# A change to a kernel

A Trainium2 kernel in raw Bass. Each change is traced through the code before it is run; then its result is given, and at the end why.

## The inputs

From the reference program:

~~~python
kernel_name = 'mk_seq_postln_d1_jaxref_r8_7ab0b0'
_drawn_inputs = setup_inputs
def setup_inputs(seed: int=0):
    np.random.seed(seed)
    _w = jnp.asarray
    def _L0_attn_setup():
        import jax, jax.numpy as jnp
        import numpy as np
        import math
        HIDDEN = 128
        HEADS = 16
        HEAD = HIDDEN // HEADS
        B, N = (2, 256)
        NEG_INF = -10000.0
        key = jax.random.key(seed)
        k1, k2, k3, k4, k5 = jax.random.split(key, 5)
        s = 1.0 / math.sqrt(HIDDEN)
        return {'encodings': jax.random.normal(k1, (B, N, HIDDEN), dtype=jnp.float32), 'attn_w': jax.random.uniform(k2, (3 * HIDDEN, HIDDEN), minval=-s, maxval=s, dtype=jnp.float32), 'attn_b': jax.random.uniform(k3, (3 * HIDDEN,), minval=-s, maxval=s, dtype=jnp.float32), 'out_w': jax.random.uniform(k4, (HIDDEN, HIDDEN), minval=-s, maxval=s, dtype=jnp.float32), 'out_b': jax.random.uniform(k5, (HIDDEN,), minval=-s, maxval=s, dtype=jnp.float32)}
    _L0_attn_in = _L0_attn_setup()
    def _L0_ffn_setup():
        import jax, jax.numpy as jnp
        import numpy as np
        INT8_MAX = 127.0
        def _absmax_scale(x, axes):
            amax = jnp.max(jnp.abs(x), axis=axes, keepdims=True)
            return jnp.maximum(amax, 1e-12) / INT8_MAX
        key = jax.random.key(seed)
        k1, k2 = jax.random.split(key)
        lhs = jax.random.normal(k1, (4, 1024, 128), dtype=jnp.float32)
        rhs = jax.random.normal(k2, (128, 128), dtype=jnp.float32)
        return {'lhs': lhs, 'rhs': rhs}
    _L0_ffn_in = _L0_ffn_setup()
    _d = {'L0_attn_encodings': _L0_attn_in['encodings'], 'L0_attn_attn_w': _L0_attn_in['attn_w'], 'L0_attn_attn_b': _L0_attn_in['attn_b'], 'L0_attn_out_w': _L0_attn_in['out_w'], 'L0_attn_out_b': _L0_attn_in['out_b'], 'L0_ffn_rhs': _L0_ffn_in['rhs']}
    _x0 = _d['L0_attn_encodings']
    _d['L0_attn_encodings'] = jax.random.normal(jax.random.fold_in(jax.random.key(seed), 1), (16, 256, 128), dtype=_x0.dtype)
    del _x0
    return _d
def setup_inputs(seed=0):
    import zlib
    import numpy as np
    out = dict(_drawn_inputs(seed))
    spreads = {}
    factors = {}
    for name, (base, spread) in spreads.items():
        noise = np.random.default_rng([zlib.crc32(name.encode()), seed]).standard_normal(out[name].shape)
        drawn = base * np.exp(spread * noise) if base else spread * noise
        out[name] = jnp.asarray(drawn.astype(out[name].dtype))
    for name, factor in factors.items():
        out[name] = (out[name] * factor).astype(out[name].dtype)
    return out
~~~

## The kernel

This version passes the check below. Parts that the changes do not touch are left out, as marked.

~~~python
import concourse.bass as bass
from concourse import mybir
from contextlib import ExitStack
F32 = mybir.dt.float32
BF16 = mybir.dt.bfloat16
ACT = mybir.ActivationFunctionType
ALU = mybir.AluOpType
AX = mybir.AxisListType
NBATCH, TOK, DIM = 16, 256, 128
HEADS, HD = 16, 8
PAIRS = HEADS // 2
TILES = TOK // 128
KB = 64
PARTS = 3
PRODUCTS = ((0, 0), (2, 0), (0, 1), (0, 2), (1, 0), (1, 1))
NPROD, ROWS = len(PRODUCTS), 2 * HD
FIRST_LOADS, READS, WRITES = 3 * NPROD, NPROD, 2 * PARTS
K_PLANE = ROWS * PAIRS * 2 * TOK
LAST_ROW, SHIFT_ROW = NPROD * ROWS, 124
DEPTH = SHIFT_ROW + 4
FIRST_WARM, SECOND_WARM = 4, 8
QK_RING, XT_RING, RING = 4, 4, 3
SCALE = float(HD) ** -0.5
MASKED = -1e30
MAGIC = 12582912.0
INT8_MAX = 127.0
EPS = 1e-5
FULL, ENDS, THIRD = 0, 1, 2
UNITS = [(kind, 4 * g + o) for g in range(2) for kind, o in ((FULL, 0), (FULL, 2), (ENDS, 0), (ENDS, 2), (THIRD, 0))]
NU = len(UNITS)
LEAD = 6
def pieces(u):
    kind, p0 = UNITS[u]
    if kind == FULL:
        return [(p0 + j, 0, TOK * j) for j in range(2)]
    if kind == ENDS:
        return [(p0 + j, blk, TOK * j + at) for j in range(2) for blk, at in ((1, 0), (3, 3 * KB))]
    return [(p0 + j, 2, 2 * KB * j) for j in range(4)]
PV_GROUPS = [(u, u + 1) for u in range(0, NU, 2)]
NPV = len(PV_GROUPS)
PV_OF_UNIT = {u: n for n, us in enumerate(PV_GROUPS) for u in us}
ACT_BANKS, DVE_BANKS = 4, 3
ACT_EXTRAS = {1: [("v", 1), ("zq", -3)], 3: [("q", 4)], 5: [("k", 4)], 7: [("heads", -1)]}
DVE_EXTRAS = {4: [("ffn", -3)], 5: [("pv", -1), ("shift", 1)], 9: [("out", -1)]}
def real(b):
    return 0 <= b < NBATCH
def every_phase():
    return range(-4, NBATCH + 3)
def phases(phase, before={}):
    for b in every_phase():
        if b in before:
            before[b]()
        phase(b)
def max_unit(b, u):
    ahead, unit = divmod(u + LEAD, NU)
    return b + 1 + ahead, unit
def ring_places(unit_of, extras):
    names = []
    for b in every_phase():
        for u in range(NU):
            names.append(unit_of(b, u))
            names += [(what, b + ahead) for what, ahead in extras.get(u, ())]
    return {name: place for place, name in enumerate(n for n in names if real(n[1]))}
ACT_AT = ring_places(lambda b, u: ("exp", b, u), ACT_EXTRAS)
DVE_AT = ring_places(lambda b, u: ("max", *max_unit(b, u)), DVE_EXTRAS)
def build_program(nc, x, xt, wqkv_t, bqkv, wo_t, bo, rhs_t, out):
    ctx = ExitStack()
    with ctx:
        def sb(name, shape, dt=F32):
            return ctx.enter_context(nc.sbuf_tensor(name, shape, dt))
        def ps(name, shape, dt=F32):
            return ctx.enter_context(nc.psum_tensor(name, shape, dt))
        def sem(name):
            return ctx.enter_context(nc.semaphore(name))
# ... lines 75 to 94 left out
        warm = sb("warm", [128, 512], BF16)
        table_taken = sb("table_taken", [128, 1])
        shift_on = sb("shift_on", [128, 2, TOK], BF16)
# ... lines 98 to 100 left out
        qk_rest = sb("qk_rest", [128, 2, TOK])
        qk_parts = [sb(f"qk_parts{i}", [128, PARTS, 2, TOK], BF16) for i in range(2)]
        part = [[qk_parts[i][:, n, :, :] for n in range(PARTS)] for i in range(2)]
        q_move = [sb(f"q_move{i}", [128, PAIRS, TOK], BF16) for i in range(QK_RING)]
        k_stat = [sb(f"k_stat{i}", [128, PAIRS, 2, TOK], BF16) for i in range(QK_RING)]
        v_stat = [sb(f"v_stat{i}", [128, 4, PAIRS, 32]) for i in range(RING)]
        part_max = sb("part_max", [128, 3, PAIRS, 10])
# ... lines 108 to 112 left out
        heads = sb("heads", [128, TILES, DIM])
# ... lines 114 to 123 left out
        stats = [sb(f"stats{n}", [128, TILES, 6]) for n in range(2)]
        moments = [sb(f"moments{n}", [128, TILES, 2]) for n in range(2)]
        rstd = [sb(f"rstd{n}", [128, 3, TILES]) for n in range(2)]
        q_image = [nc.dram_tensor(f"q_image{i}", (PARTS, ROWS, PAIRS * TOK), BF16, kind="Internal").ap()
                   for i in range(QK_RING)]
        k_image = [nc.dram_tensor(f"k_image{i}", (PARTS * K_PLANE + 2 * TOK,), BF16, kind="Internal").ap()
                   for i in range(QK_RING)]
# ... lines 131 to 137 left out
        pool_setup = sem("pool_setup")
        dve_setup = sem("dve_setup")
        pe_setup = sem("pe_setup")
        rows_set = sem("rows_set")
# ... lines 142 to 145 left out
        k0_cast = sem("k0_cast")
        first_loaded = sem("first_loaded")
        warm_zeroed = sem("warm_zeroed")
        warmed = sem("warmed")
        ones_loaded = sem("ones_loaded")
        rows_copied = [sem(f"rows_copied{i}") for i in range(QK_RING)]
        x_loaded = [sem(f"x_loaded{i}") for i in range(RING)]
        xt_loaded = [sem(f"xt_loaded{i}") for i in range(XT_RING)]
        image_written = [sem(f"image_written{i}") for i in range(QK_RING)]
        image_zeroed = [sem(f"image_zeroed{i}") for i in range(QK_RING)]
        qk_loaded = [sem(f"qk_loaded{i}") for i in range(QK_RING)]
# ... lines 157 to 159 left out
        act_emptied = sem("act_emptied")
# ... lines 161 to 163 left out
        def signal(name, n=1):
            s = sem(name)
            per[name] = n
            return name, s
# ... lines 168 to 172 left out
        qk_split = sem("qk_split")
# ... lines 174 to 183 left out
        o_made = signal("o_made", 2)
        def wait(eng, sig, b, n=None):
            if real(b):
                eng.wait_ge(sig[1], per[sig[0]] * b + (per[sig[0]] if n is None else n))
        def wait_ring(eng, sems, b, each, n=1):
            if real(b):
                eng.wait_ge(sems[b % len(sems)], 16 * (each * (b // len(sems)) + n))
        def split_of(b):
            return first_split if b == 0 else qk_split
        def wait_split(eng, b, n):
            if real(b):
                eng.wait_ge(split_of(b), n + 4 * max(b - 1, 0))
        def wait_written(eng, b):
            if real(b) and b > 0:
                eng.wait_ge(image_written[b % QK_RING], 16 * WRITES * (b // QK_RING + (b % QK_RING > 0)))
        def wait_loaded(eng, b):
            if b == 0:
                eng.wait_ge(first_loaded, 16 * FIRST_LOADS)
            elif real(b):
                eng.wait_ge(qk_loaded[b % QK_RING], 16 * READS * (b // QK_RING + (b % QK_RING > 0)))
        def place_first(eng, product, heads):
            q_part, k_part = PRODUCTS[product]
            row = ROWS * product
            if heads is None:
                eng.dma_start(q_move[0][row:row + ROWS, :, :], qk_parts[0][:, q_part, 0, :]).then_inc(first_loaded, 16)
                return
            for s in heads:
                eng.dma_start(k_stat[0][row + HD * s:row + HD * s + HD, :, s, :],
                              qk_parts[0][64 * s:64 * s + 64, k_part, 1, :]).then_inc(first_loaded, 16)
        def wait_place(eng, semaphore, at, name):
            if real(name[1]):
                eng.wait_ge(semaphore, at[name] + 1)
        POOL_FIRST = 13
        DVE_SETUP = 10
        block = ctx.enter_context(nc.Block())
        @block.sync
        def _(sp):
            def zero_image(i):
                whole = k_image[i][0:PARTS * K_PLANE].rearrange("(r a q) -> r a q", r=128, q=512)
                sp.dma_start(whole, warm[:, :].unsqueeze(1).to_broadcast([128, PARTS * K_PLANE // (128 * 512), 512])).then_inc(image_zeroed[i], 16)
            sp.dma_start(xt_in[0][:, :], xt[0]).then_inc(xt_loaded[0], 16)
            sp.dma_start(bias[:, :], bqkv.rearrange("(p x) w -> x p w", p=PAIRS)).then_inc(bias_in, 16)
            sp.dma_start(xt_in[1][:, :], xt[1]).then_inc(xt_loaded[1], 16)
            sp.wait_ge(warm_zeroed, 1)
            zero_image(1)
            sp.dma_start(wo[:, :], wo_t).then_inc(wo_in, 16)
            sp.dma_start(bo_all[:, :], bo.rearrange("(a n) -> a n", a=1).to_broadcast([128, DIM])).then_inc(wo_in, 16)
            sp.dma_start(bias_in_order[:, :], bqkv).then_inc(bias2_in, 16)
            sp.dma_start(rhst[:, :], rhs_t).then_inc(rhs_in, 16)
            for b in range(2, XT_RING):
                sp.dma_start(xt_in[b][:, :], xt[b]).then_inc(xt_loaded[b], 16)
            def load_xt(b):
                if not real(b) or b < XT_RING:
                    return
                wait_place(sp, act_emptied, ACT_AT, ("v", b - XT_RING))
                sp.dma_start(xt_in[b % XT_RING][:, :], xt[b]).then_inc(xt_loaded[b % XT_RING], 16)
            def load_x(b):
                if not real(b):
                    return
                wait(sp, xb_made, b - RING)
                sp.dma_start(x_in[b % RING][:, :, :],
                             x[b].rearrange("(t p) d -> p t d", p=128)).then_inc(x_loaded[b % RING], 16)
            def write_image(b, n):
                if not real(b) or b == 0:
                    return
                if n == 0:
                    wait_split(sp, b, 1)
                    wait_loaded(sp, b - QK_RING)
                    if b <= QK_RING:
                        sp.wait_ge(image_zeroed[b % QK_RING], 16)
                else:
                    wait_split(sp, b, 2 + n)
                k = k_image[b % QK_RING][n * K_PLANE:(n + 1) * K_PLANE + 2 * TOK].rearrange("(s e) -> s e", s=2)
                k = k[:, 0:K_PLANE // 2].rearrange("s (x q) -> s x q", q=2 * TOK)[:, :, 0:TOK]
                sp.dma_start(q_image[b % QK_RING][n].rearrange("x (p q) -> (x p) q", p=PAIRS),
                             qk_parts[b % 2][:, n, 0, :]).then_inc(image_written[b % QK_RING], 16)
                sp.dma_start(k, qk_parts[b % 2][:, n, 1, :]).then_inc(image_written[b % QK_RING], 16)
            def two_of(planes, parts):
                a, b = parts
                if a == b:
                    return planes[a].unsqueeze(0).to_broadcast([2, ROWS, planes.shape[-1]])
                return planes[a:b + 1:b - a]
            def read_image(b):
                if not real(b) or b == 0:
                    return
                wait_written(sp, b)
                wait_place(sp, act_filled, ACT_AT, ("exp", b - QK_RING, NU - 1))
                slot = b % QK_RING
                k = k_image[slot][0:PARTS * K_PLANE].rearrange("(n x q) -> n x q", n=PARTS, x=ROWS)
                for product in range(0, NPROD, 2):
                    rows = slice(ROWS * product, ROWS * (product + 2))
                    q_two, k_two = zip(*PRODUCTS[product:product + 2])
                    sp.dma_start(q_move[slot][rows, :, :], two_of(q_image[slot], q_two)).then_inc(qk_loaded[slot], 16)
                    sp.dma_start(k_stat[slot][rows, :, :, :], two_of(k, k_two)).then_inc(qk_loaded[slot], 16)
            def load_shift(b):
                if not real(b):
                    return
                wait_place(sp, dve_emptied, DVE_AT, ("shift", b))
                wait_place(sp, act_filled, ACT_AT, ("exp", b - QK_RING, NU - 1))
                for part in range(2):
                    row = SHIFT_ROW + 2 * part
                    sp.dma_start(q_move[b % QK_RING][row:row + 2, :, :].rearrange("s p (c q) -> s (p c) q", q=32),
                                 shift[:, part, :]).then_inc(shift_loaded, 16)
            def store(b):
                if not real(b):
                    return
                wait(sp, o_made, b)
                sp.dma_start(out[b].rearrange("(t p) d -> p t d", p=128), o[:, :, :]).then_inc(stored, 16)
            def set_shift_rows():
                sp.wait_ge(pool_setup, POOL_FIRST)
                sp.wait_ge(rows_set, 1)
                sp.dma_start(k_stat[0][SHIFT_ROW:DEPTH, :, :, :],
                             shift_on[SHIFT_ROW:DEPTH, :, :].unsqueeze(1).to_broadcast([4, PAIRS, 2, TOK])).then_inc(ones_loaded, 16)
            def copy_rows(i):
                if i == 1:
                    sp.wait_ge(ones_loaded, 16)
                sp.dma_start(q_move[i][LAST_ROW:SHIFT_ROW, :, :], q_move[0][LAST_ROW:SHIFT_ROW, :, :]).then_inc(rows_copied[i], 16)
                sp.dma_start(k_stat[i][LAST_ROW:DEPTH, :, :, :], k_stat[0][LAST_ROW:DEPTH, :, :, :]).then_inc(rows_copied[i], 16)
            def place_first_queries():
                sp.wait_ge(pool_setup, 1)
                sp.wait_ge(q0_cast, 1)
                for product in (0, 2, 3):
                    place_first(sp, product, None)
                wait_split(sp, 0, 3)
                for product in (4, 5):
                    place_first(sp, product, None)
                wait_split(sp, 0, 4)
                place_first(sp, 1, None)
                sp.wait_ge(rows_set, 1)
                place_first(sp, 3, range(2))
            def phase(b):
                if b == -3:
                    place_first_queries()
                    set_shift_rows()
                    zero_image(2)
                    zero_image(3)
                if b == -1:
                    load_shift(0)
                write_image(b + 3, 2)
                load_xt(b + 5)
                read_image(b + 3)
                if b in (-2, -1, 0):
                    copy_rows(b + 3)
                if b >= 0:
                    load_shift(b + 1)
                load_x(b)
                write_image(b + 4, 0)
                write_image(b + 4, 1)
                if b == -1:
                    zero_image(0)
                store(b - 3)
# ... lines 335 to 337 left out
        def _(pool):
            done = [0]
            def step(ins):
                done[0] += 1
                ins.then_inc(pool_setup, 1)
                pool.wait_ge(pool_setup, done[0])
            step(pool.memset(q_move[0][:, :, :].bitcast(F32), 0.0))
            step(pool.memset(ident[:, :], 0.0))
            step(pool.memset(identb[:, :], 0.0))
            step(pool.memset(causal[:, :], MASKED))
# ... lines 348 to 357 left out
            for row in (SHIFT_ROW, SHIFT_ROW + 2):
                step(pool.affine_select(out=shift_on[:, :, :], in_=shift_on[:, :, :], compare_op=ALU.not_equal, fill=1.0,
                                        base=-row, pattern=[[-1, 2], [0, TOK]], channel_multiplier=1))
            assert done[0] == POOL_FIRST, done[0]
            def split(b, last):
                if not real(b) or b == 0:
                    return
                first, second, third = part[b % 2]
                if not last:
                    wait_place(pool, act_emptied, ACT_AT, ("k", b))
                    wait_written(pool, b - 2)
                    if b == 2:
                        wait_loaded(pool, 0)
                    pool.tensor_copy(first, qk_f[:, :, :]).then_inc(split_of(b), 1)
                    wait_split(pool, b, 1)
                    wait_split(pool, b - 1, 4)
                    pool.tensor_tensor(qk_rest[:, :, :], qk_f[:, :, :], first,
                                       ALU.subtract).then_inc(split_of(b), 1)
                else:
                    wait_split(pool, b, 3)
                    pool.tensor_tensor(third, qk_rest[:, :, :], second,
                                       ALU.subtract).then_inc(split_of(b), 1)
            def add_bias(b):
                if not real(b):
                    return
                wait_ring(pool, x_loaded, b, 1)
                wait_place(pool, dve_emptied, DVE_AT, ("out", b - 1))
                pool.tensor_tensor(xb[:, :, :], x_in[b % RING][:, :, :],
                                   bo_sum[:, :].unsqueeze(1).to_broadcast([128, TILES, DIM]),
                                   ALU.add).then_inc(xb_made[1], 1)
            def norm_factors(b, n, have, made):
                if not real(b):
                    return
                t, m = rstd[n], moments[n]
                wait(pool, have, b)
                pool.tensor_scalar(t[:, 0, :], m[:, :, 1], EPS, 1.0, ALU.add, ALU.mult).then_inc(made[1], 1)
                wait(pool, made, b, 1)
                pool.tensor_tensor(t[:, 0, :], t[:, 0, :], minus_half[:, :], ALU.pow).then_inc(made[1], 1)
                wait(pool, made, b, 2)
                pool.tensor_tensor(t[:, 1, :], m[:, :, 0], t[:, 0, :], ALU.mult).then_inc(made[1], 1)
                wait(pool, made, b, 3)
                pool.tensor_scalar(t[:, 1, :], t[:, 1, :], -1.0, 0.0, ALU.mult, ALU.add).then_inc(made[1], 1)
            def add_residual(b):
                if not real(b):
                    return
                wait_place(pool, dve_emptied, DVE_AT, ("ffn", b))
                wait(pool, o_made, b - 1)
                pool.tensor_tensor(r[:, :, :], ffn[:, :, :], z[b % RING][:, :, :], ALU.add).then_inc(r_made[1], 1)
            def norm2(b):
                if not real(b):
                    return
                wait(pool, rstd2_made, b)
                if real(b - 1):
                    pool.wait_ge(stored, 16 * b)
                for t in range(TILES):
                    pool.tensor_scalar(o[:, t, :], r[:, t, :], rstd[1][:, 0, t:t + 1], rstd[1][:, 1, t:t + 1],
                                       ALU.mult, ALU.add).then_inc(o_made[1], 1)
            def sum_stands():
                pool.wait_ge(dve_setup, DVE_SETUP)
            def phase(b):
                split(b + 3, True)
                norm_factors(b - 2, 0, y_stats, rstd_made)
                add_bias(b - 1)
                add_residual(b - 3)
                split(b + 4, False)
                norm_factors(b - 3, 1, r_stats, rstd2_made)
                norm2(b - 3)
            phases(phase, {1: sum_stands})
        @block.scalar
        def _(act):
            def exponentials(b, u):
                if not real(b):
                    return
                at = ACT_AT["exp", b, u]
                wait(act, pv_done, b - 1, PV_OF_UNIT[u] + 1)
                act.wait_ge(act_filled, at + 1)
                act.activation(probs[u][:, :], act_bank[at % ACT_BANKS][:, :], ACT.Exp,
                               scale=SCALE).then_inc(act_emptied, 1)
            def qk_from_psum(b, w):
# ... lines 437 to 443 left out
                if w == 1:
                    src, dst = src.rearrange("c (b k) -> c b k", b=4), dst.rearrange("c (k b) -> c b k", b=4)
                act.activation(dst, src, ACT.Identity, bias=bias[:, w:w + 1]).then_inc(act_emptied, 1)
            def v_from_psum(b):
                if not real(b):
# ... lines 449 to 457 left out
            def pv_from_psum(b):
                if not real(b):
                    return
                wait(act, pv_done, b)
                wait_place(act, dve_filled, DVE_AT, ("pv", b - 1))
                act.activation(heads_t[:, :, :], pv_bank[:, :, :], ACT.Copy).then_inc(pv_out[1], 1)
            def heads_from_psum(b):
                if not real(b):
                    return
                at = ACT_AT["heads", b]
                wait_place(act, dve_filled, DVE_AT, ("out", b - 1))
                act.wait_ge(act_filled, at + 1)
                act.activation(heads_d[:, :], act_bank[at % ACT_BANKS][:, 0:TOK], ACT.Copy).then_inc(act_emptied, 1)
# ... lines 471 to 478 left out
            def round_z(b):
                if not real(b):
                    return
                wait(act, zscale_made, b)
                wait_place(act, act_filled, ACT_AT, ("zq", b - 1))
                for t in range(TILES):
                    act.activation(zq[:, t, :], z[b % RING][:, t, :], ACT.Copy, bias=MAGIC,
                                   scale=zscale[:, 2, t:t + 1]).then_inc(zq_made[1], 1)
# ... lines 487 to 492 left out
                act.activation(zq_t[:, :], act_bank[at % ACT_BANKS][:, 0:TOK], ACT.Copy,
                               bias=-MAGIC).then_inc(act_emptied, 1)
            def zeros(out, cols):
                src = warm[:, :].bitcast(F32).unsqueeze(1).to_broadcast([128, cols // 256, 256])
                return act.activation(out.rearrange("r (a c) -> r a c", c=256), src, ACT.Copy)
            def first_qk():
                at = ACT_AT["q", 0]
                act.wait_ge(act_filled, at + 1)
                q = act_bank[at % ACT_BANKS][:, 0:TOK]
                act.activation(part[0][0][:, 0, :], q, ACT.Identity, bias=bias[:, 0:1]).then_inc(q0_cast, 1)
                act.activation(qk_f[:, 0, :], q, ACT.Identity, bias=bias[:, 0:1]).then_inc(act_emptied, 1)
                act.wait_ge(rows_set, 1)
                act.wait_ge(k0_cast, 1)
                for product in (0, 1, 4):
                    place_first(act, product, range(2))
                wait_split(act, 0, 3)
                for product in (2, 5):
                    place_first(act, product, range(2))
                wait_split(act, 0, 1)
                zeros(v_stat[0][:, :, :, :].rearrange("r b p i -> r (b p i)"), 1024).then_inc(act_emptied, 1)
            def later_rows():
                for i in range(1, RING):
                    last = zeros(v_stat[i][:, :, :, :].rearrange("r b p i -> r (b p i)"), 1024)
                last.then_inc(act_setup, 1)
                act.wait_ge(act_setup, 1)
                for i in range(RING):
                    for s in range(2):
                        half = slice(64 * s, 64 * s + 64)
                        at = 16 * s + HD
                        act.activation(v_stat[i][half, :, :, at:at + 1],
                                       warm[half, 0:32].rearrange("r (b p i) -> r b p i", b=4, i=1), ACT.Copy, bias=1.0)
            act.dma_start(wqkv[:, :, :], wqkv_t).then_inc(w_in, 16)
            act.wait_ge(warm_zeroed, 1)
            act.activation(table_taken[:, :], warm[:, 0:1], ACT.Exp).then_inc(warmed, 1)
            act.wait_ge(w_in, 16)
            act.activation(wqk[:, 0, :].rearrange("c (x p) -> c x p", p=PAIRS),
                           wqkv[:, 0, :].rearrange("c (p x) -> c x p", p=PAIRS), ACT.Copy).then_inc(wqk_ordered, 1)
            act.wait_ge(bias_in, 16)
            first_qk()
            def phase(b):
                for u in range(NU):
                    exponentials(b, u)
                    if u == 1:
                        pv_from_psum(b - 1)
                        v_from_psum(b + 1)
                        zq_from_psum(b - 3)
                    if u == 3 and b > -4:
                        qk_from_psum(b + 4, 0)
                    if u == 4:
                        norm1(b - 2)
                    if u == 5 and b > -4:
                        qk_from_psum(b + 4, 1)
                    if u == 7:
                        heads_from_psum(b - 1)
                    if u == 8:
                        round_z(b - 2)
            phases(phase, {-1: later_rows})
        @block.vector
        def _(dve):
            def step(ins, n):
                ins.then_inc(dve_setup, 1)
                dve.wait_ge(dve_setup, n)
            dve.memset(warm[:, :].bitcast(F32), 0.0).then_inc(warm_zeroed, 1)
            dve.memset(k_stat[0][:, :, :, :].bitcast(F32), 0.0).then_inc(rows_set, 1)
            dve.memset(part_max[:, :, :, :], MASKED).then_inc(rows_set, 1)
            dve.wait_ge(rows_set, 2)
            dve.wait_ge(w_in, 16)
            dve.tensor_copy(wqk[:, 1, :].rearrange("c (x p) -> c x p", p=PAIRS),
                            wqkv[:, 1, :].rearrange("c (p x) -> c x p", p=PAIRS)).then_inc(wqk_ordered, 1)
            def rhs_scales():
                dve.wait_ge(pool_setup, 10)
                dve.wait_ge(bias2_in, 16)
                step(dve.tensor_scalar(bv_all[:, :], ones[:, :], bias_in_order[:, 2:3], None, ALU.mult), 1)
# ... lines 566 to 569 left out
            def set_up():
                step(dve.tensor_scalar(rhs_int[:, :], rhst[:, :], rcol[:, 2:3], MAGIC, ALU.mult, ALU.add), 5)
                step(dve.tensor_scalar(rhs_tq[:, :], rhs_int[:, :], MAGIC, None, ALU.subtract), 6)
                step(dve.tensor_scalar(rhs_diag[:, :], ident[:, :], rcol[:, 1:2], None, ALU.mult), 7)
            def set_up_sums():
                dve.wait_ge(pe_setup, 2)
                dve.wait_ge(wo_in, 32)
                step(dve.tensor_tensor(bo_sum[:, :], pv_bank[:, 0, 0:DIM], bo_all[:, :], ALU.add), 8)
                step(dve.tensor_copy(rhs_scale[:, :], pv_bank[:, 0, DIM:2 * DIM]), 9)
                dve.wait_ge(pe_setup, 3)
                dve.tensor_copy(rhs_q[:, :], pv_bank[:, 1, 0:64].bitcast(BF16)).then_inc(dve_setup, 1)
# ... lines 581 to 603 left out
            def second_part(b):
                if real(b):
                    wait_split(dve, b, 2)
                    dve.tensor_copy(part[b % 2][1], qk_rest[:, :, :]).then_inc(split_of(b), 1)
# ... lines 608 to 697 left out
            def phase(b):
                if b == -3:
                    second_part(1)
                for u in range(NU):
                    maxima(*max_unit(b, u))
                    if u == 1:
                        first_sum(b - 2, 2)
                    if u == 3:
                        join_maxima(b + 1)
                    if u == 4:
                        scale_ffn(b - 3)
                    if u == 5:
                        normalise(b - 1, 0)
                        make_shift(b + 1, 0)
                        normalise(b - 1, 1)
                        make_shift(b + 1, 1)
                        make_shift(b + 1, 2)
                        if b == -1:
                            rhs_scales()
                            set_up()
                    if u == 6:
                        scales(b - 2, 0)
                        second_stats(b - 3, 0)
                    if u == 7:
                        scales(b - 2, 1)
                        second_stats(b - 3, 1)
                        scales(b - 2, 2)
                    if u == 8 and b > -3:
                        second_part(b + 4)
                    if u == 9:
                        first_sum(b - 1, 0)
                        first_sum(b - 1, 1)
                        if b == -1:
                            set_up_sums()
            def split_first():
                at = ACT_AT["k", 0]
                dve.wait_ge(bias_in, 16)
                dve.wait_ge(act_filled, at + 1)
                k = act_bank[at % ACT_BANKS][:, 0:TOK].rearrange("c (b k) -> c b k", b=4)
                k_first = part[0][0][:, 1, :].rearrange("c (k b) -> c b k", b=4)
                k_rest = qk_rest[:, 1, :].rearrange("c (k b) -> c b k", b=4)
                dve.tensor_scalar(k_first, k, bias[:, 1:2], None, ALU.add).then_inc(k0_cast, 1)
                dve.wait_ge(k0_cast, 1)
                dve.scalar_tensor_tensor(out=k_rest, in0=k, scalar=bias[:, 1:2], in1=k_first, op0=ALU.add,
                                         op1=ALU.subtract).then_inc(first_split, 1)
                wait_place(dve, act_emptied, ACT_AT, ("q", 0))
                dve.tensor_tensor(qk_rest[:, 0, :], qk_f[:, 0, :], part[0][0][:, 0, :],
                                  ALU.subtract).then_inc(first_split, 1)
                second_part(0)
                wait_split(dve, 0, 3)
                dve.tensor_tensor(part[0][2], qk_rest[:, :, :], part[0][1],
                                  ALU.subtract).then_inc(first_split, 1)
            split_first()
            phases(phase)
        @block.tensor
        def _(pe):
            def act_ring(name):
                at = ACT_AT[name]
                if at >= ACT_BANKS:
                    pe.wait_ge(act_emptied, at + 1 - ACT_BANKS)
                return act_bank[at % ACT_BANKS]
            def dve_ring(name):
                at = DVE_AT[name]
                if at >= DVE_BANKS:
                    pe.wait_ge(dve_emptied, at + 1 - DVE_BANKS)
                return dve_bank[at % DVE_BANKS]
            def scores(b, u, bank, rows):
                kind, p0 = UNITS[u]
                for p, blk, at in pieces(u):
                    keys = k_stat[b % QK_RING][0:rows, p, :, :].rearrange("r s (k b) -> r (s k) b", b=4)[:, :, blk]
                    pe.matmul(bank[:, at:at + TOK - blk * KB], keys, q_move[b % QK_RING][0:rows, p, blk * KB:TOK],
                              start=(at == 0), stop=False, skip_group_check=True)
                columns = bank[:, :].rearrange("k (p n q) -> k p n q", p=2, q=KB)[:, :, 0:(1, 4, 4)[kind]:(1, 3, 2)[kind], :]
                return pe.matmul(columns, identb[:, :],
                                 causal[:, :].unsqueeze(1).unsqueeze(1).to_broadcast([128, 2, 1 if kind == FULL else 2, KB]),
                                 start=False, stop=True, skip_group_check=True)
            def scores_for_max(b, u):
                if not real(b):
                    return
                if u == 0:
                    if b == 0:
                        pe.wait_ge(pool_setup, 10)
                    wait_loaded(pe, b)
                    if 0 < b < QK_RING:
                        pe.wait_ge(rows_copied[b], 32)
                scores(b, u, dve_ring(("max", b, u)), SHIFT_ROW).then_inc(dve_filled, 1)
            def scores_for_exp(b, u):
                if not real(b):
                    return
                if u == 0:
                    if b == 0:
                        warm_up(SECOND_WARM)
                        pe.wait_ge(ones_loaded, 16)
                    pe.wait_ge(shift_loaded, 32 * (b + 1))
                scores(b, u, act_ring(("exp", b, u)), DEPTH).then_inc(act_filled, 1)
            def pv(b, n):
                if not real(b):
                    return
                us = PV_GROUPS[n]
                if n == 0:
                    wait(pe, pv_out, b - 1)
                    wait_place(pe, act_emptied, ACT_AT, ("v", b))
                wait_place(pe, act_emptied, ACT_AT, ("exp", b, us[-1]))
                for u in us:
                    for p, blk, at in pieces(u):
                        col = 32 * (p % 4)
                        last = pe.matmul(pv_bank[col:col + 32, p // 4, blk * KB:TOK], v_stat[b % RING][:, blk, p, :],
                                         probs[u][:, at:at + TOK - blk * KB], start=(n == 0), stop=(blk == 2),
                                         skip_group_check=True)
                last.then_inc(pv_done[1], 1)
            def turn_maxima(b):
                if not real(b):
# ... lines 810 to 887 left out
            def warm_up(n):
                pe.wait_ge(warm_zeroed, 1)
                for _ in range(n):
                    last = pe.matmul(pv_bank[:, :, :], warm[:, 0:128], warm[:, :], start=True, stop=True)
                last.then_inc(warmed, 1)
            def phase(b):
                if b < -1:
                    project_qk(b + 4, 0)
                    project_qk(b + 4, 1)
                for u in range(NU):
                    scores_for_max(*max_unit(b, u))
                    scores_for_exp(b, u)
                    if u == 1:
                        pv(b - 1, 4)
                        project_v(b + 1)
                        turn_zq(b - 3)
                    if u == 3:
                        if b >= -1:
                            project_qk(b + 4, 0)
                        pv(b, 0)
                    if u == 4:
                        feed_forward(b - 3)
                    if u == 5:
                        turn_pv(b - 1)
                        turn_maxima(b + 1)
                        if b >= -1:
                            project_qk(b + 4, 1)
                        pv(b, 1)
                        if b == NBATCH:
                            warm_up(4)
                    if u == 7:
                        turn_heads(b - 1)
                        pv(b, 2)
                        if b == NBATCH:
                            warm_up(2)
                    if u == 9:
                        if b == -1:
                            setup()
                        project_out(b - 1)
                        pv(b, 3)
# ... lines 928 to 931 left out
def kernel(L0_attn_encodings, L0_attn_attn_w, L0_attn_attn_b, L0_attn_out_w, L0_attn_out_b, L0_ffn_rhs):
# ... lines 933 to 948 left out
    args = [nc.dram_tensor(n, a.shape, mybir.dt.from_np(a.dtype), kind="ExternalInput").ap() for n, a in arrays.items()]
    out = nc.dram_tensor("out_dram", (NBATCH, TOK, DIM), F32, kind="ExternalOutput").ap()
# ... lines 951 to 954 left out
~~~

## The check

Each version is built for the chip and then run in the instruction-level simulator with its race detector on. The run must end, and the outputs must be finite and agree with the reference within bounds. A version can fail by a data race, a semaphore race, a deadlock, NaN or inf, wrong values, a read of memory that it has not written, or a refusal by the build. The simulator fills memory that was never written with NaN and refuses most reads of bytes that still belong to an earlier tile.

## Change 1, to the kernel above

~~~diff
--- before.py
+++ after.py
@@ -14,11 +14,13 @@
 PARTS = 3
 PRODUCTS = ((0, 0), (2, 0), (0, 1), (0, 2), (1, 0), (1, 1))
 NPROD, ROWS = len(PRODUCTS), 2 * HD
-FIRST_LOADS, READS, WRITES = 3 * NPROD, NPROD, 2 * PARTS
-K_PLANE = ROWS * PAIRS * 2 * TOK
+FIRST_LOADS, READS, WRITES = 2 * NPROD, NPROD, 2 * PARTS
+PAD = 32
+Q_PAIR, K_PAIR = TOK + PAD, 2 * TOK + PAD
+K_PLANE = ROWS * PAIRS * K_PAIR
 LAST_ROW, SHIFT_ROW = NPROD * ROWS, 124
 DEPTH = SHIFT_ROW + 4
-FIRST_WARM, SECOND_WARM = 4, 8
+FIRST_WARM = 4
 QK_RING, XT_RING, RING = 4, 4, 3
 SCALE = float(HD) ** -0.5
 MASKED = -1e30
@@ -101,6 +103,7 @@
         qk_rest = sb("qk_rest", [128, 2, TOK])
         qk_parts = [sb(f"qk_parts{i}", [128, PARTS, 2, TOK], BF16) for i in range(2)]
         part = [[qk_parts[i][:, n, :, :] for n in range(PARTS)] for i in range(2)]
+        k_apart = sb("k_apart", [128, PARTS, 2, TOK], BF16)
         q_move = [sb(f"q_move{i}", [128, PAIRS, TOK], BF16) for i in range(QK_RING)]
         k_stat = [sb(f"k_stat{i}", [128, PAIRS, 2, TOK], BF16) for i in range(QK_RING)]
         v_stat = [sb(f"v_stat{i}", [128, 4, PAIRS, 32]) for i in range(RING)]
@@ -124,7 +127,7 @@
         stats = [sb(f"stats{n}", [128, TILES, 6]) for n in range(2)]
         moments = [sb(f"moments{n}", [128, TILES, 2]) for n in range(2)]
         rstd = [sb(f"rstd{n}", [128, 3, TILES]) for n in range(2)]
-        q_image = [nc.dram_tensor(f"q_image{i}", (PARTS, ROWS, PAIRS * TOK), BF16, kind="Internal").ap()
+        q_image = [nc.dram_tensor(f"q_image{i}", (PARTS, ROWS * PAIRS, Q_PAIR), BF16, kind="Internal").ap()
                    for i in range(QK_RING)]
         k_image = [nc.dram_tensor(f"k_image{i}", (PARTS * K_PLANE + 2 * TOK,), BF16, kind="Internal").ap()
                    for i in range(QK_RING)]
@@ -147,8 +150,8 @@
         first_loaded = sem("first_loaded")
         warm_zeroed = sem("warm_zeroed")
         warmed = sem("warmed")
-        ones_loaded = sem("ones_loaded")
-        rows_copied = [sem(f"rows_copied{i}") for i in range(QK_RING)]
+        k_apart_made = sem("k_apart_made")
+        rows_stand = [sem(f"rows_stand{i}") for i in range(QK_RING)]
         x_loaded = [sem(f"x_loaded{i}") for i in range(RING)]
         xt_loaded = [sem(f"xt_loaded{i}") for i in range(XT_RING)]
         image_written = [sem(f"image_written{i}") for i in range(QK_RING)]
@@ -201,31 +204,27 @@
                 eng.wait_ge(first_loaded, 16 * FIRST_LOADS)
             elif real(b):
                 eng.wait_ge(qk_loaded[b % QK_RING], 16 * READS * (b // QK_RING + (b % QK_RING > 0)))
-        def place_first(eng, product, heads):
+        def shift_rows(i):
+            out = k_stat[i][LAST_ROW:128, :, :, :].bitcast(F32)
+            return out, shift_on[LAST_ROW:128, :, :].bitcast(F32).unsqueeze(1).to_broadcast([128 - LAST_ROW, PAIRS, 2, TOK // 2])
+        def place_first(eng, product, w):
             q_part, k_part = PRODUCTS[product]
             row = ROWS * product
-            if heads is None:
+            if w == 0:
                 eng.dma_start(q_move[0][row:row + ROWS, :, :], qk_parts[0][:, q_part, 0, :]).then_inc(first_loaded, 16)
-                return
-            for s in heads:
-                eng.dma_start(k_stat[0][row + HD * s:row + HD * s + HD, :, s, :],
-                              qk_parts[0][64 * s:64 * s + 64, k_part, 1, :]).then_inc(first_loaded, 16)
+            else:
+                eng.dma_start(k_stat[0][row:row + ROWS, :, :, :], k_apart[:, k_part, :, :]).then_inc(first_loaded, 16)
         def wait_place(eng, semaphore, at, name):
             if real(name[1]):
                 eng.wait_ge(semaphore, at[name] + 1)
-        POOL_FIRST = 13
+        POOL_FIRST = 14
         DVE_SETUP = 10
         block = ctx.enter_context(nc.Block())
         @block.sync
         def _(sp):
-            def zero_image(i):
-                whole = k_image[i][0:PARTS * K_PLANE].rearrange("(r a q) -> r a q", r=128, q=512)
-                sp.dma_start(whole, warm[:, :].unsqueeze(1).to_broadcast([128, PARTS * K_PLANE // (128 * 512), 512])).then_inc(image_zeroed[i], 16)
             sp.dma_start(xt_in[0][:, :], xt[0]).then_inc(xt_loaded[0], 16)
             sp.dma_start(bias[:, :], bqkv.rearrange("(p x) w -> x p w", p=PAIRS)).then_inc(bias_in, 16)
             sp.dma_start(xt_in[1][:, :], xt[1]).then_inc(xt_loaded[1], 16)
-            sp.wait_ge(warm_zeroed, 1)
-            zero_image(1)
             sp.dma_start(wo[:, :], wo_t).then_inc(wo_in, 16)
             sp.dma_start(bo_all[:, :], bo.rearrange("(a n) -> a n", a=1).to_broadcast([128, DIM])).then_inc(wo_in, 16)
             sp.dma_start(bias_in_order[:, :], bqkv).then_inc(bias2_in, 16)
@@ -243,6 +242,9 @@
                 wait(sp, xb_made, b - RING)
                 sp.dma_start(x_in[b % RING][:, :, :],
                              x[b].rearrange("(t p) d -> p t d", p=128)).then_inc(x_loaded[b % RING], 16)
+            def zero_image(i):
+                blocks = k_image[i][0:PARTS * K_PLANE].rearrange("(r a q) -> r a q", r=128, q=K_PAIR)[:, :, 0:2 * TOK]
+                sp.dma_start(blocks, warm[:, :].unsqueeze(1).to_broadcast([128, PARTS, 2 * TOK])).then_inc(image_zeroed[i], 16)
             def write_image(b, n):
                 if not real(b) or b == 0:
                     return
@@ -253,28 +255,29 @@
                         sp.wait_ge(image_zeroed[b % QK_RING], 16)
                 else:
                     wait_split(sp, b, 2 + n)
-                k = k_image[b % QK_RING][n * K_PLANE:(n + 1) * K_PLANE + 2 * TOK].rearrange("(s e) -> s e", s=2)
-                k = k[:, 0:K_PLANE // 2].rearrange("s (x q) -> s x q", q=2 * TOK)[:, :, 0:TOK]
-                sp.dma_start(q_image[b % QK_RING][n].rearrange("x (p q) -> (x p) q", p=PAIRS),
+                half = K_PLANE // 2
+                k = k_image[b % QK_RING][n * K_PLANE:n * K_PLANE + 2 * (half + TOK)].rearrange("(s e) -> s e", s=2)
+                k = k[:, 0:half].rearrange("s (x q) -> s x q", q=K_PAIR)[:, :, 0:TOK]
+                sp.dma_start(q_image[b % QK_RING][n, :, 0:TOK],
                              qk_parts[b % 2][:, n, 0, :]).then_inc(image_written[b % QK_RING], 16)
                 sp.dma_start(k, qk_parts[b % 2][:, n, 1, :]).then_inc(image_written[b % QK_RING], 16)
-            def two_of(planes, parts):
+            def two_of(planes, parts, size):
                 a, b = parts
                 if a == b:
-                    return planes[a].unsqueeze(0).to_broadcast([2, ROWS, planes.shape[-1]])
-                return planes[a:b + 1:b - a]
+                    return planes[a, :, 0:size].unsqueeze(0).to_broadcast([2, ROWS * PAIRS, size])
+                return planes[a:b + 1:b - a, :, 0:size]
             def read_image(b):
                 if not real(b) or b == 0:
                     return
                 wait_written(sp, b)
                 wait_place(sp, act_filled, ACT_AT, ("exp", b - QK_RING, NU - 1))
                 slot = b % QK_RING
-                k = k_image[slot][0:PARTS * K_PLANE].rearrange("(n x q) -> n x q", n=PARTS, x=ROWS)
+                k = k_image[slot][0:PARTS * K_PLANE].rearrange("(n x q) -> n x q", n=PARTS, q=K_PAIR)
                 for product in range(0, NPROD, 2):
                     rows = slice(ROWS * product, ROWS * (product + 2))
                     q_two, k_two = zip(*PRODUCTS[product:product + 2])
-                    sp.dma_start(q_move[slot][rows, :, :], two_of(q_image[slot], q_two)).then_inc(qk_loaded[slot], 16)
-                    sp.dma_start(k_stat[slot][rows, :, :, :], two_of(k, k_two)).then_inc(qk_loaded[slot], 16)
+                    sp.dma_start(q_move[slot][rows, :, :], two_of(q_image[slot], q_two, TOK)).then_inc(qk_loaded[slot], 16)
+                    sp.dma_start(k_stat[slot][rows, :, :, :], two_of(k, k_two, 2 * TOK)).then_inc(qk_loaded[slot], 16)
             def load_shift(b):
                 if not real(b):
                     return
@@ -289,44 +292,31 @@
                     return
                 wait(sp, o_made, b)
                 sp.dma_start(out[b].rearrange("(t p) d -> p t d", p=128), o[:, :, :]).then_inc(stored, 16)
-            def set_shift_rows():
-                sp.wait_ge(pool_setup, POOL_FIRST)
-                sp.wait_ge(rows_set, 1)
-                sp.dma_start(k_stat[0][SHIFT_ROW:DEPTH, :, :, :],
-                             shift_on[SHIFT_ROW:DEPTH, :, :].unsqueeze(1).to_broadcast([4, PAIRS, 2, TOK])).then_inc(ones_loaded, 16)
-            def copy_rows(i):
-                if i == 1:
-                    sp.wait_ge(ones_loaded, 16)
-                sp.dma_start(q_move[i][LAST_ROW:SHIFT_ROW, :, :], q_move[0][LAST_ROW:SHIFT_ROW, :, :]).then_inc(rows_copied[i], 16)
-                sp.dma_start(k_stat[i][LAST_ROW:DEPTH, :, :, :], k_stat[0][LAST_ROW:DEPTH, :, :, :]).then_inc(rows_copied[i], 16)
-            def place_first_queries():
-                sp.wait_ge(pool_setup, 1)
+            def place_first_batch():
                 sp.wait_ge(q0_cast, 1)
                 for product in (0, 2, 3):
-                    place_first(sp, product, None)
+                    place_first(sp, product, 0)
                 wait_split(sp, 0, 3)
                 for product in (4, 5):
-                    place_first(sp, product, None)
+                    place_first(sp, product, 0)
                 wait_split(sp, 0, 4)
-                place_first(sp, 1, None)
-                sp.wait_ge(rows_set, 1)
-                place_first(sp, 3, range(2))
+                place_first(sp, 1, 0)
+                sp.wait_ge(k_apart_made, 6)
+                place_first(sp, 3, 1)
             def phase(b):
                 if b == -3:
-                    place_first_queries()
-                    set_shift_rows()
-                    zero_image(2)
-                    zero_image(3)
-                if b == -1:
-                    load_shift(0)
+                    place_first_batch()
+                    zero_image(1)
                 write_image(b + 3, 2)
+                if b < 0:
+                    load_shift(b + 1)
+                read_image(b + 3)
                 load_xt(b + 5)
-                read_image(b + 3)
-                if b in (-2, -1, 0):
-                    copy_rows(b + 3)
                 if b >= 0:
                     load_shift(b + 1)
                 load_x(b)
+                if b in (-2, -1):
+                    zero_image(b + 4)
                 write_image(b + 4, 0)
                 write_image(b + 4, 1)
                 if b == -1:
@@ -341,7 +331,7 @@
                 done[0] += 1
                 ins.then_inc(pool_setup, 1)
                 pool.wait_ge(pool_setup, done[0])
-            step(pool.memset(q_move[0][:, :, :].bitcast(F32), 0.0))
+            step(pool.memset(q_move[0][LAST_ROW:128, :, :].bitcast(F32), 0.0))
             step(pool.memset(ident[:, :], 0.0))
             step(pool.memset(identb[:, :], 0.0))
             step(pool.memset(causal[:, :], MASKED))
@@ -358,7 +348,18 @@
             for row in (SHIFT_ROW, SHIFT_ROW + 2):
                 step(pool.affine_select(out=shift_on[:, :, :], in_=shift_on[:, :, :], compare_op=ALU.not_equal, fill=1.0,
                                         base=-row, pattern=[[-1, 2], [0, TOK]], channel_multiplier=1))
+            step(pool.memset(k_apart[:, :, :, :].bitcast(F32), 0.0))
             assert done[0] == POOL_FIRST, done[0]
+            def set_k_apart():
+                for n in range(PARTS):
+                    if n == 0:
+                        pool.wait_ge(k0_cast, 1)
+                    else:
+                        wait_split(pool, 0, 2 + n)
+                    for s in range(2):
+                        half = slice(64 * s, 64 * s + 64)
+                        pool.tensor_copy(k_apart[half, n, s, :], part[0][n][half, 1, :]).then_inc(k_apart_made, 1)
+                        pool.wait_ge(k_apart_made, 2 * n + s + 1)
             def split(b, last):
                 if not real(b) or b == 0:
                     return
@@ -422,6 +423,7 @@
                 split(b + 4, False)
                 norm_factors(b - 3, 1, r_stats, rstd2_made)
                 norm2(b - 3)
+            set_k_apart()
             phases(phase, {1: sum_stands})
         @block.scalar
         def _(act):
@@ -493,7 +495,8 @@
                 act.activation(zq_t[:, :], act_bank[at % ACT_BANKS][:, 0:TOK], ACT.Copy,
                                bias=-MAGIC).then_inc(act_emptied, 1)
             def zeros(out, cols):
-                src = warm[:, :].bitcast(F32).unsqueeze(1).to_broadcast([128, cols // 256, 256])
+                rows = out.shape[0]
+                src = warm[128 - rows:128, :].bitcast(F32).unsqueeze(1).to_broadcast([rows, cols // 256, 256])
                 return act.activation(out.rearrange("r (a c) -> r a c", c=256), src, ACT.Copy)
             def first_qk():
                 at = ACT_AT["q", 0]
@@ -501,16 +504,21 @@
                 q = act_bank[at % ACT_BANKS][:, 0:TOK]
                 act.activation(part[0][0][:, 0, :], q, ACT.Identity, bias=bias[:, 0:1]).then_inc(q0_cast, 1)
                 act.activation(qk_f[:, 0, :], q, ACT.Identity, bias=bias[:, 0:1]).then_inc(act_emptied, 1)
-                act.wait_ge(rows_set, 1)
-                act.wait_ge(k0_cast, 1)
+                act.wait_ge(k_apart_made, 2)
                 for product in (0, 1, 4):
-                    place_first(act, product, range(2))
-                wait_split(act, 0, 3)
+                    place_first(act, product, 1)
+                act.wait_ge(k_apart_made, 4)
                 for product in (2, 5):
-                    place_first(act, product, range(2))
+                    place_first(act, product, 1)
                 wait_split(act, 0, 1)
                 zeros(v_stat[0][:, :, :, :].rearrange("r b p i -> r (b p i)"), 1024).then_inc(act_emptied, 1)
+            def clear_queries(i):
+                last = zeros(q_move[i][LAST_ROW:128, :, :].rearrange("r p q -> r (p q)").bitcast(F32), 1024)
+                last.then_inc(rows_stand[i], 1)
             def later_rows():
+                for i in (2, 3):
+                    clear_queries(i)
+                    act.activation(*shift_rows(i), ACT.Copy).then_inc(rows_stand[i], 1)
                 for i in range(1, RING):
                     last = zeros(v_stat[i][:, :, :, :].rearrange("r b p i -> r (b p i)"), 1024)
                 last.then_inc(act_setup, 1)
@@ -546,16 +554,14 @@
                         heads_from_psum(b - 1)
                     if u == 8:
                         round_z(b - 2)
-            phases(phase, {-1: later_rows})
+            phases(phase, {-2: lambda: clear_queries(1), -1: later_rows})
         @block.vector
         def _(dve):
             def step(ins, n):
                 ins.then_inc(dve_setup, 1)
                 dve.wait_ge(dve_setup, n)
             dve.memset(warm[:, :].bitcast(F32), 0.0).then_inc(warm_zeroed, 1)
-            dve.memset(k_stat[0][:, :, :, :].bitcast(F32), 0.0).then_inc(rows_set, 1)
-            dve.memset(part_max[:, :, :, :], MASKED).then_inc(rows_set, 1)
-            dve.wait_ge(rows_set, 2)
+            dve.memset(part_max[:, :, :, :], MASKED)
             dve.wait_ge(w_in, 16)
             dve.tensor_copy(wqk[:, 1, :].rearrange("c (x p) -> c x p", p=PAIRS),
                             wqkv[:, 1, :].rearrange("c (p x) -> c x p", p=PAIRS)).then_inc(wqk_ordered, 1)
@@ -747,6 +753,9 @@
                 wait_split(dve, 0, 3)
                 dve.tensor_tensor(part[0][2], qk_rest[:, :, :], part[0][1],
                                   ALU.subtract).then_inc(first_split, 1)
+                dve.wait_ge(pool_setup, POOL_FIRST - 1)
+                for i in range(2):
+                    dve.tensor_copy(*shift_rows(i)).then_inc(rows_stand[i], 1)
             split_first()
             phases(phase)
         @block.tensor
@@ -778,16 +787,13 @@
                     if b == 0:
                         pe.wait_ge(pool_setup, 10)
                     wait_loaded(pe, b)
-                    if 0 < b < QK_RING:
-                        pe.wait_ge(rows_copied[b], 32)
+                    if b < QK_RING:
+                        pe.wait_ge(rows_stand[b], 1 if b == 0 else 2)
                 scores(b, u, dve_ring(("max", b, u)), SHIFT_ROW).then_inc(dve_filled, 1)
             def scores_for_exp(b, u):
                 if not real(b):
                     return
                 if u == 0:
-                    if b == 0:
-                        warm_up(SECOND_WARM)
-                        pe.wait_ge(ones_loaded, 16)
                     pe.wait_ge(shift_loaded, 32 * (b + 1))
                 scores(b, u, act_ring(("exp", b, u)), DEPTH).then_inc(act_filled, 1)
             def pv(b, n):
~~~

### Trace

1. Hunks in order.
- Constants: `FIRST_LOADS` 18 to 12, `K_PAIR` = 544, `Q_PAIR` = 288, `K_PLANE` = 16·8·544 = 69632, `SECOND_WARM` removed.
- New SBUF `k_apart` [128,3,2,256] bf16.
- `q_image` becomes (3,128,288).
- `ones_loaded` and `rows_copied` are replaced by `k_apart_made` and `rows_stand`.
- `shift_rows` is new; `place_first` loads keys from `k_apart`; `POOL_FIRST` = 14.
- The early `sp.wait_ge(warm_zeroed, 1)` and `zero_image(1)` go; `zero_image` is rewritten.
- `write_image`, `two_of` and `read_image` use padded rows.
- `set_shift_rows` and `copy_rows` go; `place_first_batch` drops the `pool_setup` and `rows_set` waits; the SP phase is reordered.
- Pool: the `q_move[0]` memset covers rows 96:128 only; a `k_apart` memset and `set_k_apart` are added.
- ACT: `zeros` on 32 rows, `first_qk` waits on `k_apart_made`, `clear_queries`, shift rows for slots 2 and 3.
- DVE: the `k_stat[0]` memset and all `rows_set` lines go; `shift_rows(0)` and `shift_rows(1)` are copied.
- PE: waits on `rows_stand`; the second warm-up and the `ones_loaded` wait go.

2. `first_loaded` count. SP places queries 0, 2, 3, 4, 5, 1 and key 3 (7 DMAs). ACT places keys 0, 1, 4, 2, 5 (5 DMAs). The total is 12 = `FIRST_LOADS`. Key parts: products 0, 1, 4 use part 0 after `k_apart_made` ≥ 2; products 2, 5 use part 1 after ≥ 4; product 3 uses part 2 after ≥ 6. `set_k_apart` raises the count to 2n+s+1 and waits each time, so the thresholds match. The memset of `k_apart` is a `step` and completes first.

3. Layout of `k_apart`. The source partition c = 8x+p carries [2,256]; the destination is row x, pair p, [2,256]. Partitions 0:64 (x < 8) hold data at s = 0 and zero at s = 1; partitions 64:128 the reverse. That equals the old placement at rows `row + HD*s`, slot s. The copies start at partitions 0 and 64 on both sides.

4. Image addresses. `half` = 34816 = 64·544. For s = 1 the offset is half + 256 + 544x, that is row 64+x, columns 256:512. For n = 2 the slice ends at 3·K_PLANE + 512, the tensor's size. `zero_image` gives a = 208896/(128·544) = 3 and clears columns 0:512 of all 384 rows; `read_image` reads columns 0:512 only, and `q_image` columns 0:256, all written. The pads are never read.

5. Zeroing order. `zero_image(1)` is issued in phase -3 before `write_image(1, 0)`, `zero_image(2)` in -2, `zero_image(3)` in -1 before `write_image(3, 0)`, `zero_image(0)` at the end of -1 for b = 4; each write waits on `image_zeroed`. Is `warm` zeroed without the removed wait? SP waits `q0_cast`, raised by ACT after `act.wait_ge(warm_zeroed, 1)`, so the chain holds.

6. `rows_stand` counts. Slot 0 gets 1 (DVE), wait 1. Slot 1 gets DVE plus `clear_queries(1)` = 2. Slots 2 and 3 get two ACT increments each = 2. Each wait asks for the full count. The last writer of `shift_on` is step 13 = `POOL_FIRST - 1`, which DVE waits for. ACT's read in `later_rows` follows `k_apart_made`, which Pool raises after step 14. Rows 96:128 of `q_move[0]` are covered by `pe.wait_ge(pool_setup, 10)`. All new engine operands start at partition 96 on both sides, fp32 views in SBUF.

7. Is there a cycle through `rows_stand`? `max_unit(b, u)` gives batch b+2 unit 0 at u = 4. Batch 1 is reached in PE phase -1; `clear_queries(1)` runs before ACT phase -2, after `first_qk` and the projections of batch 1 in phase -3. Batch 2 is reached in PE phase 0; `later_rows` precedes ACT phase -1. SP's `load_shift(0)` stands before `read_image(2)` and waits on DVE `("shift", 0)`, which needs the maxima of batch 0, and of batch 1 units 0 and 1, whose `read_image(1)` was issued in phase -2. No cycle shows.

8. `clear_queries(i)` writes rows 96:128, which includes the shift rows 124:128 that `load_shift(i)` writes by DMA. `load_shift(i)` waits on DVE `("shift", i)`, filled by PE after `scores_for_max(i, 0)` waited on `rows_stand[i]`. The two writes are ordered through that chain.

9. Removed `rows_set` lines. The old DVE code ran `dve.memset(part_max..., MASKED).then_inc(rows_set, 1)` and `dve.wait_ge(rows_set, 2)`. The new memset has no increment and no wait. The later users of `part_max` are `maxima` and `join_maxima`, which are left out. A write of MASKED is meant to be read where no maximum is written, so a same-engine read follows. Is it ordered?

10. The Trainium skill, "VectorE: DVE Perf Modes", warns that a same-engine read after a write is not made safe by the drain, and that a semaphore removes the hazard. Program order alone is therefore not taken as the closing fact; a semaphore on a later DVE instruction is needed. After the memset, `split_first` has `dve.tensor_scalar(k_first, ...).then_inc(k0_cast, 1)` followed by `dve.wait_ge(k0_cast, 1)`, and then `wait_split(dve, 0, 3)`. The Trainium skill, "PSUM — Partial Sum Buffer", states that the VectorE queue is strict FIFO and that an increment attached to an instruction fires on its completion. The DVE thus waits on the completion of later instructions of its own queue before `phases(phase)` begins, with many operations in between. These waits stand between the memset and every use of `part_max`.

11. The new copies `dve.tensor_copy(*shift_rows(i))` write `k_stat` rows 96:128, disjoint from the DMA rows 0:96. Their neighbours are the subtract into `part[0][2]` and `second_part(1)`, which share no bytes with them.

12. Reuse of `qk_parts[0]`. Pool reads it in `set_k_apart`; `split(2, False)` overwrites it after its own `k_apart_made` waits and `wait_loaded(pool, 0)`. DVE's `second_part(2)` follows `wait_split(dve, 2, 2)`, raised by Pool afterwards.

13. The removed `warm_up(SECOND_WARM)` drops one increment of `warmed`. ACT's table load and the first warm-up still give increments; no printed line waits on `warmed`, and `setup` is left out. It ran in PE phase 0, after `setup()` in phase -1, so a wait there could not have counted it. `k_apart` adds 3 KiB per partition; the total cannot be formed.

14. No printed line gives a certain fault. The riskiest access is `part_max` after its unsignalled memset, closed by `dve.wait_ge(k0_cast, 1)` on a later instruction of the same FIFO queue; if that were not accepted as order, a data race would be the first failure. Next is the shift-row write, closed by `pe.wait_ge(rows_stand[b], ...)`. The forecast is a pass.

Verdict before the run: it passes the check (chance of passing: 66 in 100).

### Result

The version passed the check. It also gave the right result on a Trainium2 chip.

## Why change 1 passed

A near version failed with a data race:

~~~text
RaceCondition: Serialization hazard (Pool instruction with Q7 core 0 reading SBUF partitions 64-79 then Pool instruction with Q7 core 4 reading SBUF partitions 64-79): the earlier instruction is Pool instruction #25 and engine Pool is only synchronized with Pool instructions through #23 when the current instruction issues; two Q7 cores both reading, or both writing, the same 16 SBUF partitions at the same time can corrupt data and hang the Pool engine (seen on trn2 hardware). Make the Pool engine wait for the earlier instruction's completion before it issues the current one.
Earlier instruction:
[cut]
~~~

From that version to this one:

~~~diff
--- before.py
+++ after.py
@@ -360,4 +360,5 @@
                         half = slice(64 * s, 64 * s + 64)
                         pool.tensor_copy(k_apart[half, n, s, :], part[0][n][half, 1, :]).then_inc(k_apart_made, 1)
+                        pool.wait_ge(k_apart_made, 2 * n + s + 1)
             def split(b, last):
                 if not real(b) or b == 0:
~~~

The place most open to a fault is the new `set_k_apart` on Pool. It issues six copies in a row, `pool.tensor_copy(k_apart[half, n, s, :], part[0][n][half, 1, :])`, alternating between partitions 0:64 and 64:128. The Trainium skill, "GPSIMD Engine Reference", states that consecutive Pool instructions are no barrier between the eight Q7 cores: a core starts the next instruction as soon as its own share is done.

The line `pool.wait_ge(k_apart_made, 2 * n + s + 1)` makes Pool wait for each copy to complete (counts 1 to 6) before it issues its next instruction, the one after the sixth copy included. The near version lacks only that line. Its message reports core 0 and core 4 both reading partitions 64-79, with #25 unsynchronized. Core 0 reading 64-79 fits a copy on 64:128, with the cores counted from the instruction's first partition. Core 4 reading 64-79 fits an instruction that starts at partition 0 and spans more than 64 partitions, which none of the six copies does. The later instruction is then one after the copies, such as `pool.tensor_copy(first, qk_f[:, :, :])` in `split`; the message is cut and does not name it.

The deciding rule, that two cores must not both read or both write the same 16 partitions at once, comes from the message. On trn2 this has been seen to corrupt data and hang the engine, as the message says; the near version was not run on a chip.

The trace in hindsight. One sentence is false as worded: step 6's "All new engine operands start at partition 96 on both sides, fp32 views in SBUF" does not hold for the new copies into `k_apart`, which are bf16 and start at partitions 0 and 64, as step 3 says. Steps 2, 4, 6 and 8 recount correctly (12 loads, `half` = 34816, a = 3, counts 1, 2, 2, 2). Step 2 quotes the waits in `set_k_apart` only as making the thresholds match and never tests the Pool copies against the Pool instructions that follow them, the hazard those waits close; step 14 ranked `part_max` as riskiest instead. Steps 9 and 10 rested on the left-out `maxima` and `join_maxima`, step 13 on the left-out `setup`, which might have waited on `warmed`, and an unformed space total. The pass settles these three for the check; the chip run gave the right result.

To carry over. When a change adds a Pool instruction on a partition slice that does not start at partition 0, check that a wait or an explicit drain on Pool completes it before a later Pool instruction from another start partition reads the same 16 partitions that it reads, or writes the same 16 partitions that it writes, even where both only read them.
